# A change to a kernel

A Trainium2 kernel in Tile for eight cores. Each change is traced through the code before it is run; then its result is given, and at the end why.

## The inputs

From the reference program:

~~~python
kernel_name = 'mk_seq_postln_d2_jaxref_r8_9a316b'
~~~

The reference program's inputs, by name, type and shape, before any split over the cores:

~~~text
L0_attn_x: bfloat16 [16, 256, 128]
L0_attn_q_w: bfloat16 [16, 64, 128]
L0_attn_q_b: bfloat16 [16, 1, 64]
L0_attn_k_w: bfloat16 [16, 64, 128]
L0_attn_k_b: bfloat16 [16, 1, 64]
L0_attn_v_w: bfloat16 [16, 64, 128]
L0_attn_v_b: bfloat16 [16, 1, 64]
L0_attn_l_w: bfloat16 [128, 1024]
L0_attn_l_b: bfloat16 [1, 128]
L0_ffn_gate_w: bfloat16 [64, 128]
L0_ffn_gate_bias: bfloat16 [64]
L0_ffn_Wg: bfloat16 [64, 88, 128]
L0_ffn_Wu: bfloat16 [64, 88, 128]
L0_ffn_Wd: bfloat16 [64, 128, 88]
L0_ffn_Sg: bfloat16 [176, 128]
L0_ffn_Su: bfloat16 [176, 128]
L0_ffn_Sd: bfloat16 [128, 176]
L1_attn_wq: bfloat16 [128, 128]
L1_attn_bq: bfloat16 [128]
L1_attn_wk: bfloat16 [128, 128]
L1_attn_bk: bfloat16 [128]
L1_attn_wv: bfloat16 [128, 128]
L1_attn_bv: bfloat16 [128]
L1_attn_wo: bfloat16 [128, 128]
L1_attn_bo: bfloat16 [128]
L1_attn_rot_cos: bfloat16 [512, 4]
L1_attn_rot_sin: bfloat16 [512, 4]
L1_ffn_CB: bfloat16 [128, 128]
L1_ffn_SCB: bfloat16 [128]
L1_ffn_bias: bfloat16 [128]
~~~

## The kernel

This version passes the check below.

~~~python
import contextlib
import numpy as np
import ml_dtypes
import concourse.bass as bass
from concourse import mybir
BF = mybir.dt.bfloat16
F32 = mybir.dt.float32
AF = mybir.ActivationFunctionType
OP = mybir.AluOpType
AX = mybir.AxisListType
def input_shard_spec():
    return {"L0_attn_x": (("core_a", "core_b", "hbm"), None, None)}
def _consts():
    ident = np.eye(128, dtype=np.float32)
    sel = np.zeros((128, 4, 128), np.float32)
    for eg in range(4):
        for p in range(128):
            sel[eg * 16 + p // 8, eg, p] = 1.0
    p = np.arange(128)
    kmask = np.zeros((128, 64), np.float32)
    kmask[:] = (((p % 32) // 8)[:, None] == (np.arange(64) // 16)[None, :])
    vmask = np.zeros((128, 32), np.float32)
    vmask[:] = (((p % 64) // 16)[:, None] == (np.arange(32) // 8)[None, :])
    rep8 = (np.arange(128)[None, :] % 8 == p[:, None]).astype(np.float32)
    hsel = ((p % 32)[:, None] == ((p % 64) // 16)[None, :]).astype(np.float32)
    cen = np.eye(128, dtype=np.float32) - 1.0 / 128.0
    return np.concatenate([ident, sel.reshape(128, 512), kmask, vmask, rep8, cen, hsel], axis=1)
def kernel(tc, ins, outs):
    nc = tc.nc
    out = outs[0]
    PE, DVE, ACT, POOL, SP = nc.tensor, nc.vector, nc.scalar, nc.gpsimd, nc.sync
    cst_d = nc.inline_tensor(_consts().astype(ml_dtypes.bfloat16), name="cst_bf")
    id32_d = nc.inline_tensor(np.eye(128, dtype=np.float32), name="cst_id32")
    with (
        tc.sbuf_pool(name="w", bufs=1) as W,
        tc.sbuf_pool(name="work", bufs=2) as S,
        tc.psum_pool(name="ps", bufs=4) as PS,
        tc.psum_pool(name="pm", bufs=2) as PM,
        tc.psum_pool(name="pacc", bufs=2) as PA,
        contextlib.ExitStack() as stack,
        tc.manual_schedule(),
    ):
        def wt(shape, name, d=BF):
            return W.tile(shape, d, name=name)
        def mm(name="mm", d=F32):
            return PM.tile([128, 2048 // (4 if d == F32 else 2)], d, name=name, tag="mm")
        def sb(name="s"):
            return PS.tile([128, 512], F32, name=name, tag="s")
        x_d = ins["L0_attn_x"]
        xT = wt([128, 512], "xT")
        wkT = wt([128, 1024], "wkT")
        wqT = wt([128, 1024], "wqT")
        wvT = wt([128, 1024], "wvT")
        kb = wt([128, 8], "kb")
        vb = wt([128, 1024], "vb")
        cst = wt([128, 128 + 512 + 64 + 32 + 128 + 128 + 128], "cst")
        ident = cst[:, 0:128]
        sel = cst[:, 128:640].rearrange("p (g q) -> p g q", g=4)
        kmask = cst[:, 640:704]
        vmask = cst[:, 704:736]
        rep8 = cst[:, 736:864]
        cen = cst[:, 864:992]
        hsel = cst[:, 992:1120]
        id32 = wt([128, 128], "id32", F32)
        xtok = wt([128, 4, 128], "xtok")
        def hpd(k):
            return ins[k][:, :, :].rearrange("h p d -> (h p) d")
        def bload(eng, key, n, name, pool=None):
            t = (pool or wt)([128, n], name)
            eng.dma_start(out=t[:], in_=ins[key][:, :].flatten().partition_broadcast(128)
                          if len(ins[key].shape) == 2 else ins[key][:].partition_broadcast(128))
            return t
        wdn = [wt([128, 16, 88], f"wdn{g}") for g in range(4)]
        lwT = wt([128, 8, 128], "lwT")
        gwT = wt([128, 64], "gwT")
        sgT = wt([128, 176], "sgT")
        suT = wt([128, 176], "suT")
        wgT = [wt([128, 128, 11], f"wgT{g}") for g in range(4)]
        wuT = [wt([128, 128, 11], f"wuT{g}") for g in range(4)]
        sdn = wt([128, 176], "sdn")
        def load_wdn(g):
            SP.dma_start(out=wdn[g][:], in_=ins["L0_ffn_Wd"][g * 16:(g + 1) * 16].rearrange("e h i -> h e i"))
        idb = wt([128, 128], "idb")
        idle = wt([128, 512], "idle")
        DVE.memset(idle[:], 0.0)
        def keep_clock(t, n):
            for _ in range(n):
                PE.matmul(t[:], idle[:, 0:128], idle[:], start=True, stop=True)
        ACT.dma_start(
            out=xtok[:].rearrange("p (b i) d -> p b (i d)", b=2),
            in_=x_d[:, :, :].rearrange("b (p i) d -> p b (i d)", i=2))
        ACT.dma_start(out=idb[:], in_=cst_d[:, 0:128])
        POOL.dma_start(out=kb[:], in_=ins["L0_attn_k_b"][:, :, :].flatten().rearrange("(a q) -> q a", q=128))
        mhalf = wt([128, 2], "mhalf", F32)
        POOL.memset(mhalf[:], -0.5)
        SP.dma_start_transpose(wkT[:], hpd("L0_attn_k_w"))
        SP.dma_start_transpose(wqT[:], hpd("L0_attn_q_w"))
        SP.dma_start_transpose(wvT[:], hpd("L0_attn_v_w"))
        SP.dma_start(out=vb[:], in_=ins["L0_attn_v_b"][:, :, :].flatten().partition_broadcast(128))
        lb = bload(POOL, "L0_attn_l_b", 128, "lb")
        POOL.dma_start(out=id32[:], in_=id32_d[:, :])
        gb = bload(POOL, "L0_ffn_gate_bias", 64, "gb")
        SP.dma_start(out=cst[:], in_=cst_d[:, :])
        load_wdn(0)
        SP.dma_start_transpose(lwT[:], ins["L0_attn_l_w"][:, :])
        SP.dma_start_transpose(gwT[:], ins["L0_ffn_gate_w"][:, :])
        SP.dma_start_transpose(sgT[:], ins["L0_ffn_Sg"][:, :])
        SP.dma_start_transpose(suT[:], ins["L0_ffn_Su"][:, :])
        SP.dma_start(out=sdn[:], in_=ins["L0_ffn_Sd"][:, :])
        for g in range(4):
            SP.dma_start_transpose(wgT[g][:].rearrange("d p a -> d (p a)"),
                                   ins["L0_ffn_Wg"][g * 16:(g + 1) * 16].rearrange("e i d -> (e i) d"))
            SP.dma_start_transpose(wuT[g][:].rearrange("d p a -> d (p a)"),
                                   ins["L0_ffn_Wu"][g * 16:(g + 1) * 16].rearrange("e i d -> (e i) d"))
            if g < 3:
                load_wdn(g + 1)
        sq = {}
        for k in ("wk", "wq", "wv", "wo"):
            sq[k] = wt([128, 128], k + "T1")
            SP.dma_start_transpose(sq[k][:], ins["L1_attn_" + k][:, :])
        cbT0 = wt([128, 128], "cbT0")
        SP.dma_start_transpose(cbT0[:], ins["L1_ffn_CB"][:, :])
        keep_clock(sb("clk"), 9)
        for b in range(2):
            xp = mm("xp", BF)
            for i in range(2):
                PE.transpose(xp[:, i * 128:(i + 1) * 128], xtok[:, 2 * b + i, :], idb[:])
            DVE.tensor_copy(xT[:, b * 256:(b + 1) * 256].rearrange("d (p i) -> d i p", i=2),
                            xp[:, :256].rearrange("d (i p) -> d i p", i=2))
        keep_clock(sb("clk"), 2)
        gbh = wt([128, 64], "gbh", F32)
        POOL.tensor_scalar(gbh[:], gb[:], 0.5, None, op0=OP.add)
        xr = wt([128, 4, 128], "xr", F32)
        POOL.tensor_tensor(xr[:], xtok[:], lb[:].unsqueeze(1).to_broadcast([128, 4, 128]), op=OP.add)
        wdT = [wt([128, 11, 128], f"wdT{g}") for g in range(4)]
        sdT = wt([128, 2, 128], "sdT")
        def prep_wd(k):
            tp = mm("wdp", BF)
            if k == 6:
                for s in range(2):
                    PE.transpose(tp[:88, s * 128:(s + 1) * 128], sdn[:, s * 88:(s + 1) * 88], ident)
                DVE.tensor_copy(sdT[:88].rearrange("p s h -> p (s h)"), tp[:88, :256])
                return
            idx = list(range(k * 8, min(k * 8 + 8, 44)))
            for n, t in enumerate(idx):
                g, a = divmod(t, 11)
                PE.transpose(tp[:, n * 128:(n + 1) * 128],
                             wdn[g][:].rearrange("h e i -> h (e i)")[:, a:1408:11], ident)
            n0 = 0
            while n0 < len(idx):
                g, a = divmod(idx[n0], 11)
                n1 = n0
                while n1 < len(idx) and idx[n1] // 11 == g:
                    n1 += 1
                DVE.tensor_copy(wdT[g][:, a:a + n1 - n0, :],
                                tp[:, n0 * 128:n1 * 128].rearrange("p (a h) -> p a h", h=128))
                n0 = n1
        P1 = {}
        def load_l1():
            P1["scb"] = bload(SP, "L1_ffn_SCB", 128, "scb")
            P1["fb"] = bload(SP, "L1_ffn_bias", 128, "fb")
            P1["bocol"] = wt([128, 1], "bocol")
            SP.dma_start(out=P1["bocol"][:], in_=ins["L1_attn_bo"][:].unsqueeze(1))
            P1["won"] = wt([128, 128], "won")
            SP.dma_start(out=P1["won"][:], in_=ins["L1_attn_wo"][:, :])
            bvr = P1["bvr"] = wt([128, 64], "bvr")
            r8 = P1["r8"] = wt([8, 34], "r8")
            SP.dma_start(out=r8[:, 0:16], in_=ins["L1_attn_bq"][:].rearrange("(c d) -> d c", d=8))
            SP.dma_start(out=r8[:, 16:32], in_=ins["L1_attn_bk"][:].rearrange("(c d) -> d c", d=8))
            for two in range(2):
                SP.dma_start(out=r8[two:8:2, 32:33], in_=ins["L1_attn_rot_cos"][256].unsqueeze(1))
                SP.dma_start(out=r8[two:8:2, 33:34], in_=ins["L1_attn_rot_sin"][256].unsqueeze(1))
            for half in range(2):
                SP.dma_start(
                    out=bvr[half * 64:(half + 1) * 64, :].rearrange("p (j d) -> p j d", d=8),
                    in_=ins["L1_attn_bv"][:].rearrange("(j c d) -> c j d", c=2, d=8)[half].partition_broadcast(64))
            csd = P1["csd"] = wt([128, 8], "csd")
            SP.dma_start(out=csd[:, 0:4], in_=ins["L1_attn_rot_cos"][256].partition_broadcast(128))
            SP.dma_start(out=csd[:, 4:8], in_=ins["L1_attn_rot_sin"][256].partition_broadcast(128))
        load_l1()
        wks = wt([128, 16, 4, 8], "wks")
        wqs = wt([128, 16, 4, 8], "wqs")
        bks = wt([128, 16], "bks")
        kmf = wt([128, 4], "kmf", F32)
        cbT = wt([128, 128], "cbT")
        W2 = wt([128, 130], "W2")
        WO2 = wt([128, 130], "WO2")
        woc = wt([128, 128], "woc")
        fbc = wt([128, 128], "fbc", F32)
        ceps = wt([128, 1], "ceps", F32)
        eps = wt([128, 1], "eps", F32)
        POOL.memset(eps[:], 1e-5)
        r8s = wt([128, 34], "r8s", F32)
        bqr = r8s[:, 0:16]
        def prep_l1():
            sq2 = wt([128, 8], "sq2", F32)
            csd = P1["csd"]
            POOL.tensor_tensor(sq2[:], csd[:], csd[:], op=OP.mult)
            c2 = wt([128, 4], "c2", F32)
            POOL.tensor_tensor(c2[:], sq2[:, 0:4], sq2[:, 4:8], op=OP.add)
            kscale = wt([128, 4], "kscale", F32)
            POOL.tensor_scalar(kscale[:], c2[:], float(1.0 / np.sqrt(8.0)), None, op0=OP.mult)
            wk_sc = wt([128, 128], "wk_sc")
            POOL.tensor_tensor(
                wk_sc[:].rearrange("m (c k two) -> m c k two", c=16, two=2),
                sq["wk"][:].rearrange("m (c k two) -> m c k two", c=16, two=2),
                kscale[:].unsqueeze(1).unsqueeze(3).to_broadcast([128, 16, 4, 2]), op=OP.mult)
            POOL.tensor_copy(wks[:], wk_sc[:].rearrange("m (c d) -> m c d", d=8).unsqueeze(2).to_broadcast([128, 16, 4, 8]))
            POOL.tensor_copy(wqs[:], sq["wq"][:].rearrange("m (c d) -> m c d", d=8).unsqueeze(2).to_broadcast([128, 16, 4, 8]))
            r8p = mm("r8p")
            PE.matmul(r8p[:, :34], rep8[:8], P1["r8"][:], start=True, stop=True)
            DVE.tensor_copy(r8s[:], r8p[:, :34])
            cq2 = wt([128, 2], "cq2", F32)
            POOL.tensor_tensor(cq2[:], r8s[:, 32:34], r8s[:, 32:34], op=OP.mult)
            krow = wt([128, 1], "krow", F32)
            POOL.tensor_tensor(krow[:], cq2[:, 0:1], cq2[:, 1:2], op=OP.add)
            POOL.tensor_scalar(bks[:], r8s[:, 16:32], krow[:], float(1.0 / np.sqrt(8.0)), op0=OP.mult, op1=OP.mult)
            POOL.tensor_copy(kmf[:], kmask[:, 0:64:16])
            sc127 = wt([128, 128], "sc127", F32)
            POOL.tensor_scalar(sc127[:], P1["scb"][:], 1.0 / 127.0, None, op0=OP.mult)
            POOL.tensor_tensor(cbT[:], cbT0[:], sc127[:], op=OP.mult)
        def prep_fb():
            st = S.tile([128, 2, 6], F32, name="st")
            mv = S.tile([128, 2, 2], F32, name="mv")
            for k, t in enumerate((P1["fb"], sq["wo"])):
                DVE.bn_stats(st[:, k, :], t[:])
            for k in range(2):
                DVE.bn_aggr(mv[:, k, :], st[:, k, :])
            POOL.tensor_scalar(fbc[:], P1["fb"][:], mv[:, 0, 0:1], None, op0=OP.subtract)
            POOL.tensor_scalar(woc[:], sq["wo"][:], mv[:, 1, 0:1], None, op0=OP.subtract)
            POOL.tensor_scalar(ceps[:], mv[:, 0, 1:2], 1e-5, None, op0=OP.add)
        def cross(w):
            junk = S.tile([128, 128], BF, name="sqj")
            tot = S.tile([128, 1], F32, name="tot")
            DVE.scalar_tensor_tensor(junk[:], w[:, 0:128], 2.0 / 128.0, fbc[:], op0=OP.mult, op1=OP.mult,
                                     accum_out=tot[:])
            POOL.tensor_copy(w[:, 128:129], tot[:])
            POOL.tensor_tensor(w[:, 129:130], tot[:], w[:, 128:129], op=OP.subtract)
        def prep_w2(k):
            if k == 0:
                wp = mm("wp")
                PE.matmul(wp[:, :128], cen, cbT[:], start=True, stop=False)
                PE.matmul(wp[:, :128], cen, ident, start=False, stop=True)
                w2f = S.tile([128, 128], F32, name="w2f")
                rsum = S.tile([128, 1], F32, name="rsum")
                ACT.activation(w2f[:], wp[:, :128], AF.Copy, accum_out=rsum[:])
                mean = S.tile([128, 1], F32, name="mean")
                POOL.tensor_scalar(mean[:], rsum[:], 1.0 / 128.0, None, op0=OP.mult)
                POOL.tensor_scalar(W2[:, 0:128], w2f[:], mean[:], None, op0=OP.subtract)
            elif k == 1:
                cross(W2)
                wp2 = mm("wp2")
                PE.matmul(wp2[:, :128], P1["won"][:], W2[:, 0:128], start=True, stop=True)
                ACT.activation(WO2[:, 0:128], wp2[:, :128], AF.Copy)
            else:
                cross(WO2)
        def layernorm(zp, res, y, fill):
            z = S.tile([128, 2, 128], F32, name="z")
            DVE.tensor_tensor(z[:], zp, res, op=OP.add)
            st = S.tile([128, 2, 6], F32, name="st")
            mv = S.tile([128, 2, 2], F32, name="mv")
            for i in range(2):
                DVE.bn_stats(st[:, i, :], z[:, i, :])
            for i in range(2):
                DVE.bn_aggr(mv[:, i, :], st[:, i, :])
            ve = S.tile([128, 2], F32, name="ve")
            POOL.tensor_scalar(ve[:], mv[:, :, 1], 1e-5, None, op0=OP.add)
            rs = S.tile([128, 2], F32, name="rs")
            POOL.tensor_tensor(rs[:], ve[:], mhalf[:], op=OP.pow)
            fill()
            for i in range(2):
                DVE.tensor_scalar(y[:, i, :], z[:, i, :], mv[:, i, 0:1], rs[:, i:i + 1],
                                  op0=OP.subtract, op1=OP.mult)
        every = wt([128, 2, 8, 256], "every")
        mine = wt([128, 2, 256], "mine")
        ccs = []
        col = contextlib.ExitStack()
        def enter_collective():
            ccs.append(col.enter_context(
                tc.collective(replica_groups=[list(range(8))], shared_outs=[every[:]], sems=2)))
        DEN_LO, DEN_HI = 1.0e-15, 1.0e25
        N_OK = 128 * 576
        okc = wt([128, 3], "okc", F32)
        den0s = wt([128, 64], "den0s", F32)
        ones = wt([128, 1], "ones", F32)
        POOL.memset(ones[:], 1.0)
        total_i = wt([1, 1], "total_i", mybir.dt.int32)
        def in_range(k, v, lo, hi):
            n = v.shape[1]
            le = S.tile([128, n], BF, name=f"le{n}")
            both = S.tile([128, n], BF, name=f"both{n}")
            DVE.tensor_scalar(le[:], v, hi, None, op0=OP.is_le)
            return lambda: DVE.scalar_tensor_tensor(both[:], v, lo, le[:], op0=OP.is_ge, op1=OP.mult,
                                                    accum_out=okc[:, k:k + 1])
        def count_ok(cp):
            for k in range(3):
                PE.matmul(cp[:1, 0:1], ones[:], okc[:, k:k + 1], start=(k == 0), stop=(k == 2))
            return lambda: DVE.tensor_copy(total_i[:], cp[:1, 0:1])
        def forward(safe):
            def prep(f, *a):
                if not safe:
                    f(*a)
            l0 = contextlib.ExitStack()
            W0 = l0.enter_context(tc.sbuf_pool(name="l0", bufs=1))
            def w0(shape, name, d=BF):
                return W0.tile(shape, d, name=name)
            NEG, POS = -1.0e30, 1.0e30
            gsx = wt([128, 4, 12], "gsx", F32)
            POOL.memset(gsx[:], NEG)
            V = w0([128, 4, 1024], "V")
            qT = w0([128, 8, 512], "qT")
            kT = w0([128, 8, 512], "kT")
            den0 = wt([128, 2, 8, 2, 2], "den0", F32)
            rden0 = wt([128, 2, 8, 2, 2], "rden0", F32)
            ctxT = w0([128, 8, 512], "ctxT")
            x1 = wt([128, 4, 128], "x1", F32)
            x1T = wt([128, 512], "x1T")
            x1Tl = wt([128, 512], "x1Tl")
            def proj_qk(hp):
                kp = mm()
                PE.matmul(kp[:], wkT[:, hp * 128:(hp + 1) * 128], xT[:], start=True, stop=True)
                DVE.tensor_scalar(kT[:, hp, :], kp[:], kb[:, hp:hp + 1], None, op0=OP.add)
                qp = mm()
                PE.matmul(qp[:], wqT[:, hp * 128:(hp + 1) * 128], xT[:], start=True, stop=True)
                if hp % 2 == 0 or hp == 1:
                    ACT.activation(qT[:, hp, :], qp[:], AF.Copy)
                else:
                    DVE.tensor_copy(qT[:, hp, :], qp[:])
            def proj_v(tt, half):
                vp = mm()
                PE.matmul(vp[:], xT[:, tt * 128:(tt + 1) * 128], wvT[:, half * 512:(half + 1) * 512], start=True, stop=True)
                DVE.tensor_tensor(V[:, tt, half * 512:(half + 1) * 512], vp[:], vb[:, half * 512:(half + 1) * 512], op=OP.add)
            def scores(b, hp):
                E = W0.tile([128, 2, 2, 256], BF, name="E", bufs=6)
                sps = [sb("s0"), sb("s1")]
                for kt in range(2):
                    for hl in range(2):
                        r = slice(hl * 64, hl * 64 + 64)
                        c0 = b * 256 + kt * 128
                        PE.matmul(sps[hl][:, kt * 256:(kt + 1) * 256], kT[r, hp, c0:c0 + 128],
                                  qT[r, hp, b * 256:(b + 1) * 256], start=True, stop=True)
                if safe:
                    mx = W0.tile([128, 2, 2], F32, name="mx", bufs=2)
                    nmx = W0.tile([128, 2, 2], F32, name="nmx", bufs=2)
                    for hl in range(2):
                        DVE.tensor_reduce(mx[:, hl], sps[hl][:].rearrange("p (k q) -> p k q", k=2), axis=AX.X, op=OP.max)
                    DVE.tensor_scalar(nmx[:], mx[:], -0.125, None, op0=OP.mult)
                for hl in range(2):
                    for kt in range(2):
                        ACT.activation(E[:, hl, kt, :], sps[hl][:, kt * 256:(kt + 1) * 256], AF.Exp,
                                       bias=nmx[:, hl, kt:kt + 1] if safe else 0.0,
                                       scale=0.125, accum_out=den0[:, b, hp, kt, hl:hl + 1])
                return E
            cps = {}
            def scale_v(b, hp):
                DVE.reciprocal(rden0[:, b, hp], den0[:, b, hp])
                vs = W0.tile([128, 2, 2, 64], BF, name="vs", bufs=5)
                POOL.tensor_tensor(
                    vs[:], V[:, 2 * b:2 * b + 2, hp * 128:(hp + 1) * 128].rearrange("p k (h e) -> p k h e", h=2),
                    rden0[:, b, hp].unsqueeze(3).to_broadcast([128, 2, 2, 64]), op=OP.mult)
                return vs
            def ctx(b, hp, E, vs):
                if hp % 2 == 0:
                    cps[b] = PA.tile([128, 512], F32, name="cp", tag="acc")
                cp = cps[b]
                for kt in range(2):
                    for hl in range(2):
                        PE.matmul(cp[hl * 64:hl * 64 + 64, (hp % 2) * 256:(hp % 2) * 256 + 256], vs[:, kt, hl, :],
                                  E[:, hl, kt, :], start=(kt == 0), stop=(kt == 1))
                if hp % 2 == 1:
                    DVE.tensor_copy(ctxT[:, hp - 1:hp + 1, b * 256:(b + 1) * 256],
                                    cp[:].rearrange("p (h q) -> p h q", h=2))
            yps = {}
            def oproj(b, hps):
                if b not in yps:
                    yps[b] = mm("yp")
                for hp in hps:
                    for i in range(2):
                        PE.matmul(yps[b][:, i * 128:(i + 1) * 128], ctxT[:, hp, b * 256 + i:(b + 1) * 256:2], lwT[:, hp, :],
                                  start=(hp == 0 and i == 0), stop=(hp == 7 and i == 1))
            def ln1(b, fill):
                layernorm(yps[b][:, :256].rearrange("p (i d) -> p i d", i=2), xr[:, 2 * b:2 * b + 2, :],
                          x1[:, 2 * b:2 * b + 2, :], fill)
            def x1_t(b):
                tp = mm("tp")
                for i in range(2):
                    PE.transpose(tp[:, i * 128:(i + 1) * 128], x1[:, 2 * b + i, :], id32[:])
                cs = slice(b * 256, (b + 1) * 256)
                ACT.activation(x1T[:, cs], tp[:, :256], AF.Copy)
                DVE.tensor_tensor(x1Tl[:, cs], tp[:, :256], x1T[:, cs], op=OP.subtract)
            def half_tile(n, b):
                R, wg, wu, _ = weights(n)
                gu = sb("gu")
                cs = slice(b * 256, (b + 1) * 256)
                PE.matmul(gu[:R, 0:256], wg, x1T[:, cs], start=True, stop=True)
                PE.matmul(gu[:R, 256:512], wu, x1T[:, cs], start=True, stop=True)
                if b == 0:
                    live[n] = (S.tile([128, 512], BF, name="A0", bufs=HALF), S.tile([128, 512], BF, name="U0", bufs=HALF))
                A, U = live[n]
                ACT.activation(A[:R, cs], gu[:R, 0:256], AF.Silu)
                ACT.activation(U[:R, cs], gu[:R, 256:512], AF.Copy)
            tiles = [("s", s) for s in range(2)] + [(g, a) for g in range(4) for a in range(11)]
            NT, EARLY, HALF = len(tiles), 14, 8
            live = {}
            def weights(n):
                g, a = tiles[n]
                if g == "s":
                    return 88, sgT[:, a * 88:(a + 1) * 88], suT[:, a * 88:(a + 1) * 88], sdT[:88, a, :]
                return 128, wgT[g][:, :, a], wuT[g][:, :, a], wdT[g][:, a, :]
            steps = [(b, hp) for b in range(2) for hp in range(8)]
            extra = {1: [lambda: proj_v(0, 0), lambda: proj_v(1, 0)],
                     3: [lambda: proj_v(0, 1)], 4: [lambda: proj_v(1, 1)], 6: [lambda: prep(prep_wd, 0)],
                     7: [lambda: proj_v(2, 0), lambda: proj_v(3, 0)], 8: [lambda: prep(prep_wd, 1)],
                     9: [lambda: proj_v(2, 1), lambda: prep(prep_wd, 2)], 10: [lambda: proj_v(3, 1)], 11: [lambda: prep(prep_wd, 4)],
                     12: [lambda: oproj(0, range(8)), lambda: ln1(0, lambda: prep(prep_wd, 6))], 13: [lambda: prep(prep_wd, 3)],
                     14: [lambda: x1_t(0)]}
            pend, pend2 = [], []
            proj_qk(0)
            keep_clock(sb("clk"), 2)
            for n, (b, hp) in enumerate(steps):
                pend.append((b, hp, scores(b, hp)))
                if n == 0:
                    proj_qk(1)
                if b == 0 and hp + 2 < 8:
                    proj_qk(hp + 2)
                for f in extra.get(n, []):
                    f()
                if len(pend) > 1:
                    pb, ph, E = pend.pop(0)
                    pend2.append((pb, ph, E, scale_v(pb, ph)))
                if len(pend2) > 2:
                    ctx(*pend2.pop(0))
            pb, ph, E = pend.pop(0)
            pend2.append((pb, ph, E, scale_v(pb, ph)))
            half_tile(0, 0)
            ctx(*pend2.pop(0))
            half_tile(1, 0)
            ctx(*pend2.pop(0))
            ctx(*pend2.pop(0))
            oproj(1, range(6))
            half_tile(2, 0)
            oproj(1, (6, 7))
            ln1(1, lambda: prep(prep_wd, 5))
            for n in range(3, HALF):
                half_tile(n, 0)
            x1_t(1)
            prep(prep_l1)
            DVE.tensor_copy(den0s[:], den0[:].rearrange("p b h k l -> p (b h k l)"))
            lg = mm("lg")
            for tt in range(4):
                cs = slice(tt * 128, (tt + 1) * 128)
                PE.matmul(lg[:, tt * 64:(tt + 1) * 64], x1T[:, cs], gwT[:], start=True, stop=False)
                PE.matmul(lg[:, tt * 64:(tt + 1) * 64], x1Tl[:, cs], gwT[:], start=False, stop=True)
            th = wt([128, 256], "th", F32)
            ACT.activation(th[:], lg[:, :256], AF.Tanh, scale=0.5)
            sc = wt([128, 4, 64], "sc", F32)
            scc = wt([128, 4, 64], "scc", F32)
            DVE.scalar_tensor_tensor(scc[:], th[:].rearrange("p (a e) -> p a e", a=4), 0.5,
                                     gbh[:].unsqueeze(1).to_broadcast([128, 4, 64]), op0=OP.mult, op1=OP.add)
            DVE.tensor_scalar(sc[:].rearrange("p a e -> p (a e)"), th[:], 0.5, 0.5, op0=OP.mult, op1=OP.add)
            g3 = scc[:].rearrange("p a (g e) -> p (a g) e", e=8)
            hi = wt([128, 32, 4], "hi", F32)
            lo = wt([128, 32, 4], "lo", F32)
            DVE.tensor_tensor(hi[:], g3[:, :, 0:4], g3[:, :, 4:8], op=OP.max)
            DVE.tensor_tensor(lo[:], g3[:, :, 0:4], g3[:, :, 4:8], op=OP.min)
            for n in (2, 1):
                nh = wt([128, 32, n], f"hi{n}", F32)
                nl = wt([128, 32, n], f"lo{n}", F32)
                na = wt([128, 32, n], f"la{n}", F32)
                DVE.tensor_tensor(na[:], hi[:, :, 0:n], hi[:, :, n:2 * n], op=OP.min)
                DVE.tensor_tensor(nl[:], lo[:, :, 0:n], lo[:, :, n:2 * n], op=OP.max)
                DVE.tensor_tensor(nl[:], nl[:], na[:], op=OP.max)
                DVE.tensor_tensor(nh[:], hi[:, :, 0:n], hi[:, :, n:2 * n], op=OP.max)
                hi, lo = nh, nl
            DVE.tensor_tensor(gsx[:, :, 0:8], hi[:].rearrange("p (a g) o -> p a (g o)", a=4),
                              lo[:].rearrange("p (a g) o -> p a (g o)", a=4), op=OP.add)
            g8 = wt([128, 4, 8], "g8", F32)
            grep = wt([128, 4, 12], "grep", F32)
            for tt in range(4):
                DVE.max(g8[:, tt, :], gsx[:, tt, 0:8])
            DVE.memset(g8[:, :, 4:8], NEG)
            for tt in range(4):
                DVE.match_replace(grep[:, tt, :], g8[:, tt, :], gsx[:, tt, :], POS)
            gm = wt([128, 4, 8], "gm", F32)
            DVE.tensor_scalar(gm[:], grep[:, :, 0:8], 1.0e29, None, op0=OP.is_ge)
            msk = wt([128, 4, 64], "msk", F32)
            DVE.tensor_tensor(msk[:].rearrange("p a (g e) -> p (a g) e", e=8), g3,
                              gm[:].rearrange("p a g -> p (a g)").unsqueeze(2).to_broadcast([128, 32, 8]), op=OP.mult)
            e8 = wt([128, 4, 8], "e8", F32)
            rep = wt([128, 4, 64], "rep", F32)
            sw = wt([128, 4, 64], "sw", F32)
            swn = wt([128, 4], "swn", F32)
            for tt in range(4):
                DVE.max(e8[:, tt, :], msk[:, tt, :])
            for tt in range(4):
                DVE.match_replace(rep[:, tt, :], e8[:, tt, :], msk[:, tt, :], POS)
            for tt in range(4):
                DVE.scalar_tensor_tensor(sw[:, tt, :], rep[:, tt, :], 1.0e29, sc[:, tt, :], op0=OP.is_ge, op1=OP.mult,
                                         accum_out=swn[:, tt:tt + 1])
            swe = wt([128, 4], "swe", F32)
            DVE.tensor_scalar(swe[:], swn[:], 1e-20, None, op0=OP.add)
            swr = wt([128, 4], "swr", F32)
            DVE.reciprocal(swr[:], swe[:])
            rw = wt([128, 4, 64], "rw")
            for tt in range(4):
                DVE.tensor_scalar(rw[:, tt, :], sw[:, tt, :], swr[:, tt:tt + 1], 2.5, op0=OP.mult, op1=OP.mult)
            def rw_t():
                rwp = mm("rwp", BF)
                for tt in range(4):
                    PE.transpose(rwp[:64, tt * 128:(tt + 1) * 128], rw[:, tt, :], ident)
                DVE.tensor_copy(rwT[:], rwp[:64, :512])
            def rw_bcast(g):
                bp = mm("bp")
                PE.matmul(bp[:], sel[:64, g, :], rwT[:], start=True, stop=True)
                if g > 1:
                    ACT.activation(rwb[g][:], bp[:], AF.Copy)
                else:
                    DVE.tensor_copy(rwb[g][:], bp[:])
            rwT = wt([64, 512], "rwT")
            rwb = [wt([128, 512], f"rwb{g}") for g in range(4)]
            l0.close()
            moe = contextlib.ExitStack()
            M = moe.enter_context(tc.sbuf_pool(name="moe", bufs=1))
            acc = PA.tile([128, 512], F32, name="acc", tag="acc")
            clk = PA.tile([128, 512], F32, name="clk", tag="acc")
            def up_gate(n, by_act):
                R, wg, wu, _ = weights(n)
                pool = mm if n % 3 == 2 and n >= EARLY else sb
                gp, up = pool("gp"), pool("up")
                PE.matmul(gp[:R], wg, x1T[:], start=True, stop=True)
                PE.matmul(up[:R], wu, x1T[:], start=True, stop=True)
                A = M.tile([128, 512], BF, name="A", bufs=EARLY - HALF + 7)
                ACT.activation(A[:R], gp[:R], AF.Silu)
                if by_act:
                    U = M.tile([128, 512], BF, name="U", bufs=EARLY - HALF + 6)
                    ACT.activation(U[:R], up[:R], AF.Copy)
                    up = U
                live[n] = (A, up)
            def gate1(n, eng):
                R = weights(n)[0]
                A, U = live[n]
                g = tiles[n][0]
                if g == "s":
                    H = M.tile([128, 512], BF, name="H", bufs=10)
                    DVE.tensor_tensor(H[:R], U[:R], A[:R], op=OP.mult)
                    live[n] = (H, None)
                    return
                B = M.tile([128, 512], BF, name="B", bufs=8)
                if eng is POOL:
                    POOL.tensor_tensor(B[:], U[:], rwb[g][:], op=OP.mult)
                    live[n] = (B, A[:])
                else:
                    DVE.tensor_tensor(B[:], U[:], A[:], op=OP.mult)
                    live[n] = (B, rwb[g][:])
            def gate2(n):
                B, other = live[n]
                if other is not None:
                    H = M.tile([128, 512], BF, name="H", bufs=10)
                    DVE.tensor_tensor(H[:], B[:], other, op=OP.mult)
                    live[n] = (H, None)
                ready.append(n)
            order, ready = [], []
            def down(n):
                R, _, _, wd = weights(n)
                H, _ = live.pop(n)
                for tt in range(4):
                    PE.matmul(acc[:, tt * 128:(tt + 1) * 128], H[:R, tt * 128:(tt + 1) * 128], wd,
                              start=(len(order) == 0 and tt == 0), stop=(len(order) == NT - 1 and tt == 3))
                order.append(n)
            for n in range(HALF):
                half_tile(n, 1)
                if n % 2:
                    keep_clock(clk, 1)
            for n in range(HALF, EARLY - 2):
                up_gate(n, True)
                keep_clock(clk, 1)
            gate1(0, DVE)
            rw_t()
            gate1(1, DVE)
            up_gate(EARLY - 2, True)
            rw_bcast(0)
            rw_bcast(1)
            up_gate(EARLY - 1, True)
            ready += [0, 1]
            gate1(2, POOL)
            for m in (3, 4):
                gate1(m, DVE)
            for m in (3, 4):
                gate2(m)
            back = list(range(5, EARLY))
            fast, slow, prev = [], [(EARLY + 1, 2)], None
            for n in range(EARLY, NT + 1):
                if n < NT:
                    up_gate(n, n % 2 == 0)
                    if n % 2 == 0:
                        gate1(n, POOL)
                while len(ready) > (2 if n < NT - 5 else 2 + n - (NT - 5)):
                    down(ready.pop(0))
                if prev is not None and prev % 2:
                    gate1(prev, DVE)
                if back and n % 5 in (0, 2):
                    m = back.pop(0)
                    if n % 5:
                        gate1(m, DVE)
                        fast.append(m)
                    else:
                        gate1(m, POOL)
                        slow.append((n + 2, m))
                if fast:
                    gate2(fast.pop(0))
                if prev is not None:
                    if prev % 2:
                        fast.append(prev)
                    else:
                        slow.append((n + 1, prev))
                while slow and slow[0][0] <= n:
                    gate2(slow.pop(0)[1])
                prev = n
                if n in (EARLY + 2, EARLY + 8):
                    rw_bcast(2 if n == EARLY + 2 else 3)
                if n == EARLY + 6:
                    prep(prep_fb)
                if n in (EARLY + 9, EARLY + 14, EARLY + 18):
                    prep(prep_w2, (EARLY + 9, EARLY + 14, EARLY + 18).index(n))
                if n == EARLY + 12 and not safe:
                    in_range(0, den0s[:], DEN_LO, DEN_HI)()
            rest = fast + [m for _, m in slow]
            for m in back:
                gate1(m, DVE)
                if rest:
                    gate2(rest.pop(0))
                rest.append(m)
                while len(ready) > 2:
                    down(ready.pop(0))
            for m in rest:
                gate2(m)
            for m in ready:
                down(m)
            keep_clock(clk, 7)
            ACT.preload_act_table_set("natural_log_exp_and_others")
            moe.close()
            l1 = contextlib.ExitStack()
            W1 = l1.enter_context(tc.sbuf_pool(name="l1", bufs=1))
            def w1(shape, name, d=BF):
                return W1.tile(shape, d, name=name)
            if not safe:
                enter_collective()
            x2 = w1([128, 4, 128], "x2")
            x2T = w1([128, 2, 256], "x2T")
            Kb = w1([128, 2, 16, 64], "Kb")
            Qa = w1([128, 2, 8, 16], "Qa", F32)
            Qf = w1([128, 2, 2, 16, 8], "Qf")
            Vn = w1([128, 8, 64], "Vn")
            Vb = w1([128, 8, 8, 32], "Vb")
            x2bT = w1([128, 2, 256], "x2bT")
            wv_e = sq["wv"][:].rearrange("m (j c d) -> m c j d", c=2, d=8)
            kmb = kmask.unsqueeze(1).to_broadcast([128, 8, 64])
            bvr = P1["bvr"]
            def bn(z):
                st = S.tile([128, 2, 6], F32, name="st")
                for i in range(2):
                    DVE.bn_stats(st[:, i, :], z[:, i, :])
                return st
            def rstd(st, on_act=True):
                mv = S.tile([128, 2, 2], F32, name="mv")
                for i in range(2):
                    DVE.bn_aggr(mv[:, i, :], st[:, i, :])
                lv = S.tile([128, 2], F32, name="lv")
                rs = S.tile([128, 2], F32, name="rs")
                if on_act:
                    ACT.activation(lv[:], mv[:, :, 1], AF.Ln, bias=eps[:])
                    ACT.activation(rs[:], lv[:], AF.Exp, scale=-0.5)
                else:
                    POOL.tensor_scalar(lv[:], mv[:, :, 1], 1e-5, None, op0=OP.add)
                    POOL.tensor_tensor(rs[:], lv[:], mhalf[:], op=OP.pow)
                return mv, rs
            def stats(z, on_act=True):
                return rstd(bn(z), on_act)
            def normed(y, z, mv, rs):
                for i in range(2):
                    DVE.tensor_scalar(y[:, i, :], z[:, i, :], mv[:, i, 0:1], rs[:, i:i + 1],
                                      op0=OP.subtract, op1=OP.mult)
            def ln2_z(b):
                z = S.tile([128, 2, 128], F32, name="z")
                DVE.tensor_tensor(z[:], acc[:, b * 256:(b + 1) * 256].rearrange("p (i d) -> p i d", i=2),
                                  x1[:, 2 * b:2 * b + 2, :], op=OP.add)
                return z
            def x2_transpose(b):
                tp = mm("tp2", BF)
                for i in range(2):
                    PE.transpose(tp[:, i * 128:(i + 1) * 128], x2[:, 2 * b + i, :], ident)
                if b == 0:
                    keep_clock(clk, 2)
                src = tp[:, :256].rearrange("d (i p) -> d i p", i=2)
                dst = x2T[:, b, :].rearrange("d (p i) -> d i p", i=2)
                DVE.tensor_copy(dst, src)
            def l1_res(b):
                POOL.tensor_tensor(x2bT[:, b], x2T[:, b], P1["bocol"][:].to_broadcast([128, 256]), op=OP.add)
            def l1_proj(b, wsrc, half, pool, bias=None):
                kp = pool("kp")
                if bias is not None:
                    PE.matmul(kp[:], ident, bias[:, half * 8:half * 8 + 8].unsqueeze(2).to_broadcast([128, 8, 64]),
                              start=True, stop=False)
                def run():
                    for c8 in range(8):
                        c = half * 8 + c8
                        for g in range(4):
                            PE.matmul(kp[g * 32:(g + 1) * 32, c8 * 64:(c8 + 1) * 64],
                                      wsrc[:, c].rearrange("m h d -> m (h d)"),
                                      x2T[:, b, g * 64:(g + 1) * 64], start=bias is None,
                                      stop=bias is None or c8 == 7)
                    return kp[:].rearrange("r (c t) -> r c t", c=8)
                return run
            def l1_k(b, half):
                cs = slice(half * 8, half * 8 + 8)
                DVE.tensor_tensor(Kb[:, b, cs], l1_proj(b, wks, half, mm, bks)(), kmb, op=OP.mult)
            def l1_qsum(b, half, h, kp):
                i4 = "r (c i) t -> r c i t"
                acc_ = Qa[:, half].rearrange(i4, i=2)
                prev = bqr[:, half * 8:half * 8 + 8].unsqueeze(2).to_broadcast([128, 8, 16]).rearrange(i4, i=2)
                dst = Qf[:, b, :, :, half * 4:half * 4 + 4].rearrange("r i t c -> r c i t")
                DVE.scalar_tensor_tensor(dst if h == 3 else acc_, kp[:, :, h * 16:(h + 1) * 16].rearrange(i4, i=2),
                                         kmf[:, h:h + 1], acc_ if h else prev, op0=OP.mult, op1=OP.add)
            def l1_vproj(b):
                vp = mm("vp1")
                PE.matmul(vp[:, :256], ident, bvr[:].unsqueeze(1).to_broadcast([128, 4, 64]), start=True, stop=False)
                for g in range(4):
                    for c2i in range(2):
                        PE.matmul(vp[c2i * 64:(c2i + 1) * 64, g * 64:(g + 1) * 64],
                                  x2T[:, b, g * 64:(g + 1) * 64], wv_e[:, c2i], start=False, stop=g == 3)
                src = vp[:, :256].rearrange("p (a f) -> p a f", a=4)
                if b == 0:
                    ACT.activation(Vn[:, 0:4], src, AF.Copy)
                else:
                    DVE.tensor_copy(Vn[:, 4:8], src)
            def l1_vb(a, eng):
                eng.tensor_tensor(Vb[:, a].rearrange("p j (h d) -> p j h d", d=8),
                                  Vn[:, a].rearrange("p (j d) -> p j d", d=8).unsqueeze(2).to_broadcast([128, 8, 4, 8]),
                                  vmask.rearrange("p (h d) -> p h d", d=8).unsqueeze(1).to_broadcast([128, 8, 4, 8]),
                                  op=OP.mult)
            nmT = w1([128, 2, 256], "nmT")
            def l1_max(b):
                mh = S.tile([128, 2, 2, 4, 4], F32, name="mh")
                for g in range(4):
                    r = slice(g * 32, (g + 1) * 32)
                    for i in range(2):
                        for half in range(2):
                            sp = sb("smax")
                            PE.matmul(sp[:], Qf[r, b, i].rearrange("r t c -> r (t c)"),
                                      Kb[r, b, half * 8:half * 8 + 8].rearrange("r c t -> r (c t)"),
                                      start=True, stop=True, tile_position=(g * 32, 0))
                            DVE.tensor_reduce(mh[:, half, i, g], sp[:].rearrange("q (c h t) -> q h c t", c=8, h=4),
                                              axis=AX.XY, op=OP.max)
                nm = S.tile([128, 2, 4, 32], BF, name="nm")
                POOL.memset(nm[:], 0.0)
                for i in range(2):
                    top = S.tile([128, 4, 4], F32, name="top")
                    DVE.tensor_tensor(top[:], mh[:, 0, i], mh[:, 1, i], op=OP.max)
                    DVE.tensor_scalar(nm[:, i, :, 0:4], top[:], -1.0, None, op0=OP.mult)
                tp = mm("tpm", BF)
                for i in range(2):
                    PE.transpose(tp[:, i * 128:(i + 1) * 128], nm[:, i].rearrange("q g h -> q (g h)"), ident)
                DVE.tensor_copy(nmT[:, b], tp[:, :256])
            def l1_scores(b, jp):
                if safe and jp == 0:
                    l1_k(b, 1)
                    l1_max(b)
                E1 = W1.tile([128, 4, 512], BF, name="E1", bufs=3)
                sps = [sb(f"l1s{g}") for g in range(4)]
                for g in range(4):
                    for j2 in range(2):
                        j = jp * 2 + j2
                        r = slice(g * 32, (g + 1) * 32)
                        PE.matmul(sps[g][:, j2 * 256:(j2 + 1) * 256],
                                  Kb[r, b, 2 * j:2 * j + 2, :].rearrange("r c t -> r (c t)"),
                                  Qf[r, b].rearrange("r i t c -> r (i t c)"), start=True, stop=not safe,
                                  tile_position=(g * 32, 0))
                        if safe:
                            PE.matmul(sps[g][:, j2 * 256:(j2 + 1) * 256], hsel[r, :], nmT[r, b], start=False, stop=True,
                                      tile_position=(g * 32, 0))
                for g in range(4):
                    ACT.activation(E1[:, g, :], sps[g][:], AF.Exp)
                return E1
            nds = {}
            def l1_pv(b, jp, E1):
                if jp == 0:
                    nds[b] = PA.tile([128, 512], F32, name="nd", tag="acc")
                nd = nds[b]
                for j2 in range(2):
                    j = jp * 2 + j2
                    for wi in range(2):
                        for g in range(4):
                            r = slice(g * 32, (g + 1) * 32)
                            PE.matmul(nd[r, wi * 256:(wi + 1) * 256],
                                      Vb[:, b * 4 + g, j, :] if wi == 0 else vmask,
                                      E1[:, g, j2 * 256:(j2 + 1) * 256],
                                      start=(j == 0 and wi == 0), stop=(j == 7 and wi == 1),
                                      tile_position=(0, g * 32))
            def l1_o(b):
                nd = nds[b]
                rd = S.tile([128, 256], F32, name="rd")
                oT = S.tile([128, 256], BF, name="oT")
                check = None
                if b == 0:
                    DVE.reciprocal(rd[:], nd[:, 256:512])
                else:
                    ld = S.tile([128, 256], F32, name="ld")
                    ACT.activation(ld[:], nd[:, 256:512], AF.Ln)
                    ACT.activation(rd[:], ld[:], AF.Exp, scale=-1.0)
                    if not safe:
                        check = in_range(2, ld[:], float(np.log(DEN_LO)), float(np.log(DEN_HI)))
                DVE.tensor_tensor(oT[:], nd[:, 0:256], rd[:], op=OP.mult)
                if not safe:
                    (check or in_range(1, nd[:, 256:512], DEN_LO, DEN_HI))()
                return oT
            def l1_out(b):
                zp, fp = mm("zp"), mm("fp")
                for i in range(2):
                    PE.matmul(zp[:, i * 128:(i + 1) * 128], x2bT[:, b, i:256:2], cen, start=(i == 0), stop=False)
                for i in range(2):
                    PE.matmul(fp[:, i * 130:(i + 1) * 130], x2bT[:, b, i:256:2], W2[:], start=(i == 0), stop=False)
                return zp, fp
            def l1_fin(b, zp, fp, oT):
                for i in range(2):
                    PE.matmul(zp[:, i * 128:(i + 1) * 128], oT[:, i * 128:(i + 1) * 128], woc[:], start=False, stop=(i == 1))
                for i in range(2):
                    PE.matmul(fp[:, i * 130:(i + 1) * 130], oT[:, i * 128:(i + 1) * 128], WO2[:], start=False, stop=(i == 1))
                fpv = fp[:, 0:260].rearrange("p (i d) -> p i d", i=2)
                ss, bb, lv, rs, t, v, lv4, rs4 = [
                    S.tile([128, 2], F32, name=k) for k in ("ss", "bb", "lv", "rs", "t", "v", "lv4", "rs4")]
                z4 = S.tile([128, 2, 128], F32, name="z4")
                def var(view):
                    st = S.tile([128, 2, 6], F32, name="st")
                    mv = S.tile([128, 2, 2], F32, name="mv")
                    for i in range(2):
                        DVE.bn_stats(st[:, i, :], view[:, i, 0:128])
                    for i in range(2):
                        DVE.bn_aggr(mv[:, i, :], st[:, i, :])
                    return mv
                if b == 0:
                    mv = var(zp[:, 0:256].rearrange("p (i d) -> p i d", i=2))
                    POOL.tensor_scalar(lv[:], mv[:, :, 1], 1e-5, None, op0=OP.add)
                    POOL.tensor_tensor(rs[:], lv[:], mhalf[:], op=OP.pow)
                else:
                    for i in range(2):
                        junk = S.tile([128, 128], BF, name="sqa")
                        ACT.activation(junk[:], zp[:, i * 128:(i + 1) * 128], AF.Square, accum_out=ss[:, i:i + 1])
                    ACT.activation(lv[:], ss[:], AF.Ln, bias=eps[:], scale=1.0 / 128.0)
                    ACT.activation(rs[:], lv[:], AF.Exp, scale=-0.5)
                aa = var(fpv)
                if b == 1 and not safe:
                    count_ok(sb("count"))()
                DVE.tensor_copy(bb[:], fpv[:, :, 128])
                DVE.tensor_tensor(bb[:], bb[:], fpv[:, :, 129], op=OP.add)
                for i in range(2):
                    DVE.scalar_tensor_tensor(t[:, i:i + 1], aa[:, i, 1:2], rs[:, i:i + 1], bb[:, i:i + 1],
                                             op0=OP.mult, op1=OP.add)
                DVE.tensor_tensor(v[:], t[:], rs[:], op=OP.mult)
                if b == 0:
                    POOL.tensor_scalar(lv4[:], v[:], ceps[:], None, op0=OP.add)
                    POOL.tensor_tensor(rs4[:], lv4[:], mhalf[:], op=OP.pow)
                else:
                    ACT.activation(lv4[:], v[:], AF.Ln, bias=ceps[:])
                    ACT.activation(rs4[:], lv4[:], AF.Exp, scale=-0.5)
                for i in range(2):
                    DVE.scalar_tensor_tensor(z4[:, i, :], fpv[:, i, 0:128], rs[:, i:i + 1], fbc[:],
                                             op0=OP.mult, op1=OP.add)
                def store():
                    for i in range(2):
                        dst = mine[:, b, i * 128:(i + 1) * 128]
                        if b == 0:
                            POOL.tensor_scalar(dst, z4[:, i, :], rs4[:, i:i + 1], None, op0=OP.mult)
                        elif i == 1:
                            ACT.activation(dst, z4[:, i, :], AF.Identity, scale=rs4[:, i:i + 1])
                        else:
                            DVE.tensor_scalar(dst, z4[:, i, :], rs4[:, i:i + 1], None, op0=OP.mult)
                return store
            z0 = ln2_z(0)
            s0 = stats(z0)
            z1 = ln2_z(1)
            st1 = bn(z1)
            kq = [l1_proj(0, wks, 0, mm, bks), l1_proj(0, wqs, 0, sb), l1_proj(0, wqs, 1, sb)]
            normed(x2[:, 0:2, :], z0, *s0)
            s1 = rstd(st1)
            x2_transpose(0)
            q0, q1 = kq[1](), kq[2]()
            k0 = kq[0]().rearrange("r c (h t) -> r c h t", h=4)
            for h in range(4):
                ACT.activation(Kb[:, 0, 0:4, h * 16:(h + 1) * 16], k0[:, 0:4, h], AF.Identity, scale=kmf[:, h:h + 1])
            l1_vproj(0)
            for h in range(4):
                l1_qsum(0, 0, h, q0)
                l1_qsum(0, 1, h, q1)
            for a in range(3):
                l1_vb(a, POOL)
            keep_clock(clk, 4)
            E = {(0, 0): l1_scores(0, 0)}
            DVE.tensor_tensor(Kb[:, 0, 4:8], k0[:, 4:8].rearrange("r c h t -> r c (h t)"), kmb[:, 0:4], op=OP.mult)
            normed(x2[:, 2:4, :], z1, *s1)
            l1_vb(3, DVE)
            x2_transpose(1)
            if not safe:
                l1_k(0, 1)
            q2 = [l1_proj(1, wqs, 0, lambda name: PA.tile([128, 512], F32, name=name, tag="acc"))(),
                  l1_proj(1, wqs, 1, mm)()]
            for h in range(4):
                for half in range(2):
                    l1_qsum(1, half, h, q2[half])
            l1_res(0)
            def piece1():
                l1_vproj(1)
                for a in range(4, 8):
                    l1_vb(a, POOL)
            def piece4():
                if not safe:
                    l1_k(1, 1)
                l1_res(1)
            def piece6():
                l1_fin(0, *l1_out(0), oTs.pop(0))()
            pieces = {0: piece1, 1: lambda: l1_k(1, 0), 2: piece4, 5: piece6}
            oTs = []
            seq = [(b, jp) for b in range(2) for jp in range(4)]
            for n, s_ in enumerate(seq):
                if n < 7:
                    E[seq[n + 1]] = l1_scores(*seq[n + 1])
                l1_pv(*s_, E.pop(s_))
                if n in pieces:
                    pieces[n]()
                if n < 7:
                    keep_clock(mm("clk"), 0 if n in pieces else 1)
                if n == 3:
                    oTs.append(l1_o(0))
            outs1 = l1_out(1)
            oT1 = l1_o(1)
            l1_fin(1, *outs1, oT1)()
            l1.close()
        forward(False)
        n_ok = nc.values_load(total_i[0:1, 0:1], min_val=0, max_val=N_OK)
        with tc.If(n_ok < N_OK, preferred_fallthrough_block=False):
            forward(True)
        cc = ccs[0]
        for b in range(2):
            cc.remote_dma_broadcast_einops(every[:, b], mine[:, b], remote_sem=cc.sems[b], repeat="R p f -> S p R f")
        for b in range(2):
            cc.wait_inc(cc.sems[b], 16, acquire=[every[:, b]])
        col.close()
        for b in range(2):
            SP.dma_start(
                out=out[:, :, :].rearrange("(r b) (p i) d -> b p r (i d)", b=2, i=2)[b], in_=every[:, b])
~~~

## The check

Each version is built for the chip and then run in the instruction-level simulator with its race detector on. The run must end, and the outputs must be finite and agree with the reference within bounds. A version can fail by a data race, a semaphore race, a deadlock, NaN or inf, wrong values, a read of memory that it has not written, or a refusal by the build. The simulator fills memory that was never written with NaN and refuses most reads of bytes that still belong to an earlier tile. Tile gives a tile its slot at its first write; tiles of one tag take their slots in the order in which the code first writes them, while other ready work may be reordered; a deadlock over slots is found when the kernel is built.

## Change 1, to the kernel above

~~~diff
--- before.py
+++ after.py
@@ -935,8 +935,8 @@
             l1_fin(1, *outs1, oT1)()
             l1.close()
         forward(False)
-        n_ok = nc.values_load(total_i[0:1, 0:1], min_val=0, max_val=N_OK)
-        with tc.If(n_ok < N_OK, preferred_fallthrough_block=False):
+        n_ok = nc.values_load(total_i[0:1, 0:1], min_val=0, max_val=N_OK + 1)
+        with tc.If(n_ok < N_OK + 1, preferred_fallthrough_block=False):
             forward(True)
         cc = ccs[0]
         for b in range(2):
~~~

### Trace

1. Hunk, line one: `max_val=N_OK` becomes `max_val=N_OK + 1` in `nc.values_load(total_i[0:1, 0:1], ...)`. Line two: the condition `n_ok < N_OK` becomes `n_ok < N_OK + 1`. Both touch one register and the branch around `forward(True)`. No tile, bank, tag or shape is altered.

2. Branch value. `N_OK = 128 * 576 = 73728`. The counts are 128·64 (`den0s`), 128·256 (`nd` for b=0) and 128·256 (`ld` for b=1), together 128·576. So `n_ok` is at most 73728, and `73728 < 73729` holds. The body now runs on every input, whereas before it ran only when a denominator was out of range. The load bound still covers the value. The question becomes whether `forward(True)`, built in both versions, executes correctly.

3. What the second pass skips. `prep` does nothing when `safe`, so `wdT`, `sdT`, `wks`, `wqs`, `bks`, `r8s`, `kmf`, `W2`, `WO2`, `woc`, `fbc` and `ceps` must survive. All are `wt` tiles created outside `forward`, written by the first pass and not recreated in the second. `xT`, `xr`, `gbh` and `P1` also lie outside. This closes. `enter_collective` is skipped too; `ccs[0]` and its semaphores come from the first pass, and the sends stand after the `If`.

4. Layer 0 under `safe`. Is the shift on the right axis? `mx[:, hl]` reduces `"p (k q) -> p k q"` over X, giving one maximum per key row and `kt`. `nmx` multiplies it by -0.125. The activation uses `bias=nmx[:, hl, kt:kt + 1]`, `scale=0.125`, and accumulates over the same q into `den0`. The shift cancels in `E * rden0`. First trip (0,0), a middle trip (1,0) and last (1,7) all write `mx` and `nmx` before they are read. The [128,1] fp32 bias is legal for ScalarE, and VectorE takes only one PSUM input. No fault here.

5. Mixture of experts. `in_range(0, ...)` is skipped; `gate1`, `gate2` and `down` do not depend on `safe`. `live` and `order` are local to each call, so the start and stop flags restart. `moe.close()` then `tc.sbuf_pool(name="l1", bufs=1)` create new layer-1 tiles, `Kb` of [128, 2, 16, 64] among them.

6. Layer 1, batch 0: who writes `Kb[:, 0, :]` before its first read? First `ACT.activation(Kb[:, 0, 0:4, h * 16:(h + 1) * 16], ...)` for h=0..3 writes columns c=0..3. `l1_vproj(0)`, `l1_qsum` and `l1_vb` do not touch `Kb`. Then `E = {(0, 0): l1_scores(0, 0)}` is traced.

7. Inside that call, `if safe and jp == 0:` runs `l1_k(b, 1)`, which writes `cs = slice(8, 16)`, so c=8..15. `l1_max(b)` follows at once. For g=0, i=0, half=0 its matmul reads `Kb[r, b, half * 8:half * 8 + 8]`, so c=0..7. Is c=4..7 written? Its only writer for b=0 is `DVE.tensor_tensor(Kb[:, 0, 4:8], ...)`, printed on the line after `l1_scores(0, 0)`. The read precedes the write in the code. Dependencies follow traced order, so that write becomes a write after the read, never its producer.

8. Does the unsafe pass meet the same thing? There `l1_scores(0, 0)` reads `Kb[r, 0, 2j:2j+2]` for j=0,1, so c=0..3 only, all written; c=4..7 is written before jp=2 and jp=3 need it. That explains why the earlier version never met the gap: only the guarded body calls `l1_max`.

9. Contents of those bytes in the second pass. `Kb` is a new tile in a new pool, and in between the second pass filled `l0` and `moe` pools. The bytes of c=4..7 hold an earlier tile's data, or none. A shift error might have cancelled arithmetically, since the same `nmT` is added to every key, but the check refuses such a read itself.

10. Remaining safe places. For b=1, `pieces[1]` runs `l1_k(1, 0)` over c=0..7 before `l1_scores(1, 0)` at n=3, and `l1_k(1, 1)` then covers 8..15; complete. `hsel` and `nmT` are written before their matmul, which accumulates with `start=False` after a `start=True` on the same columns. `nm` is zeroed before columns 0:4 are filled. These hold.

11. Weighing. The branch is certain to be taken, and the first `l1_max(0)` matmul reads `Kb[:, 0, 4:8]` before its only writer in every schedule that keeps traced dependencies. No earlier fault was found. Forecast: a refused read of unwritten or earlier-tile memory in the fallback pass.

Verdict before the run: it reads memory that it has not written, or goes out of bounds (chance of passing: 13 in 100).

### Result

The version read memory that it had not written, or went out of bounds.

~~~text
concourse.bass_interp.WorkerFailure: Worker process crashed during simulation: 1 (exit code 1), 2 (exit code 1), 3 (exit code 1), 4 (exit code 1), 5 (exit code 1), 6 (exit code 1), 7 (exit code 1), 8 (exit code 1)
Worker 1 raised RuntimeError: Attempt to read data for sbuf tensor Kb_3876 (id: 676) accessed memory that's potentially conflicting with
- A_3712 (line 532, id: 643)
(The other workers' errors are in this exception's `raised`, and on stderr.)
~~~

## Trying a fix

Step 7 found it. The message's tensor `Kb_3876` (id 676) is the second pass's `Kb`; the unwritten `Kb[:, 0, 4:8]` still holds bytes of `A_3712` (id 643, line 532), an up-gate tile. The repair must put that slice's writer ahead of `l1_scores(0, 0)`.

~~~diff
--- before.py
+++ after.py
@@ -895,6 +895,6 @@
                 l1_vb(a, POOL)
             keep_clock(clk, 4)
+            DVE.tensor_tensor(Kb[:, 0, 4:8], k0[:, 4:8].rearrange("r c h t -> r c (h t)"), kmb[:, 0:4], op=OP.mult)
             E = {(0, 0): l1_scores(0, 0)}
-            DVE.tensor_tensor(Kb[:, 0, 4:8], k0[:, 4:8].rearrange("r c h t -> r c (h t)"), kmb[:, 0:4], op=OP.mult)
             normed(x2[:, 2:4, :], z1, *s1)
             l1_vb(3, DVE)
~~~

The ACT copies, the moved DVE write and `l1_k(0, 1)` now cover columns 0 to 15 of `Kb` before `l1_max(0)` reads them. Batch 1 is already complete. The moved line needs only `k0` and `kmb`, both ready, and frees its `mm` slot sooner, so no new slot wait appears. The remaining risk is a fault in the fallback's later part, which has not run until now: wrong values or a race after the branch. The shift and `hsel` indices recount correctly. Chance of passing: 84 in 100.

The patched version passed the check.

The patch cures the fault: the branch still always runs, so this pass covers the whole fallback, including batch 1 and the final sends, though not on a chip. It gives up nothing of the change. In the first pass `l1_scores(0, 0)` issues no VectorE work, so the moved write keeps its place in that engine's order. The inputs do not show the fallback mending a denominator that is out of range.

## Why change 1 failed

The deciding rule is the check's own: it refuses most reads of bytes that still belong to an earlier tile, this matmul's among them, and a writer traced after a read can only be ordered behind it. Before the change the condition `n_ok < N_OK` protected these lines: the original passed with the same order in its fallback, so the check's inputs do not take that branch.

A chip taking the branch would use stale bytes in the row maximum. The same `nmT` is added to every key, so values of moderate size cancel, but a very large value could ruin the softmax (not run).

The trace in hindsight. Steps 6 and 7 decided it. One detail of step 8 is false: it says that c=4..7 is needed by jp=2 and jp=3. With `j = jp * 2 + j2` and the read `Kb[r, b, 2 * j:2 * j + 2, :]`, jp=1 reads c=4..7, and jp=2 and jp=3 read c=8..15. The write of c=4..7 still stood before `l1_scores(0, 1)`, so the step's conclusion about the unsafe pass holds. Step 9 left open whether the bytes held an earlier tile or none; the message settles it for an earlier tile. The failing run stopped before the fallback's layer-1 work on batch 1, but the patched version ran through it and its outputs agreed with the reference.

To carry over. When a change makes a rarely taken branch run always, trace that branch's own reads against every write before them in its order; here a maximum over eight columns stood ahead of the line that fills four of them.
